# A change to a kernel

A Trainium2 kernel in raw Bass. Each change is traced through the code before it is run; then its result is given, and at the end why.

## The inputs

The reference program's inputs, by name, type and shape:

~~~text
x: float32 [2500, 256]
src: int32 [40000]
dst: int32 [40000]
edge_weight: float32 [40000]
L0_gnn_W0: float32 [256, 256]
L0_gnn_al0: float32 [8, 32]
L0_gnn_ar0: float32 [8, 32]
L0_gnn_b0: float32 [256]
L0_gnn_W1: float32 [256, 256]
L0_gnn_al1: float32 [8, 32]
L0_gnn_ar1: float32 [8, 32]
L0_gnn_b1: float32 [256]
L2_gnn_wn0: float32 [256, 512]
L2_gnn_wr0: float32 [256, 512]
L2_gnn_b0: float32 [512]
L2_gnn_wn1: float32 [512, 256]
L2_gnn_wr1: float32 [512, 256]
L2_gnn_b1: float32 [256]
L2_gnn_wn2: float32 [256, 128]
L2_gnn_wr2: float32 [256, 128]
L2_gnn_b2: float32 [128]
L2_gnn_dw0: float32 [128, 256]
L2_gnn_db0: float32 [256]
L2_gnn_dw1: float32 [256, 512]
L2_gnn_db1: float32 [512]
L2_gnn_dw2: float32 [512, 256]
L2_gnn_db2: float32 [256]
L3_gnn_W: float32 [4, 256, 64]
L3_gnn_a: float32 [4, 1, 128]
~~~

## The kernel

This version passes the check below. Parts that the changes do not touch are left out, as marked.

~~~python
import concourse.bass as bass
from concourse import mybir
from contextlib import ExitStack
P = 128
N = 2500
E = 40000
D = 256
NT = (N + P - 1) // P
NP = NT * P
LAST = N - (NT - 1) * P
NCH = (E + P - 1) // P
NG = (NCH + P - 1) // P
CENTRE = NP // 2
FAR = 1.0e6
BIG = float(2 ** 60)
LO = 2048.0
# ... lines 17 to 21 left out
class Chain:
    def __init__(self, eng, sem):
        self.eng, self.sem, self.base, self.n = eng, sem, 0, 0
    def __call__(self, ins):
        ins.then_inc(self.sem, 1)
        self.n += 1
        return ins
    def wait(self):
        self.eng.wait_ge(self.sem, self.base + self.n)
# ... lines 31 to 36 left out
def build(nc, x, src, dst, ew, gat0, gat1, sage, dec, gat3, out):
    f32, f16, bf16, i32 = mybir.dt.float32, mybir.dt.float16, mybir.dt.bfloat16, mybir.dt.int32
    ALU, ACT, AX = mybir.AluOpType, mybir.ActivationFunctionType, mybir.AxisListType
    ds = bass.ds
    top = ExitStack()
    with top:
        def sb(name, shape, dt, ctx=top):
            return ctx.enter_context(nc.sbuf_tensor(name, shape, dt))
        names = [0]
        used = []
        class Phase(ExitStack):
            def sb(self, name, shape, dt):
                names[0] += 1
                return self.enter_context(nc.sbuf_tensor(f"{name}_{names[0]}", shape, dt))
            def ps(self, name, shape, dt=f32):
                names[0] += 1
                return self.enter_context(nc.psum_tensor(f"{name}_{names[0]}", shape, dt))
            def sem(self, name):
                names[0] += 1
                handle = nc.alloc_semaphore(f"{name}_{names[0]}")
                self.callback(lambda: used.append(handle))
                return handle
            def __exit__(self, *failure):
                done = super().__exit__(*failure)
                if used and failure[0] is None:
                    nc.clear_and_free_semaphores(list(used))
                    nc.all_engine_barrier()
                    used.clear()
                return done
        C = sb("C", [P, NT * NP], f16)
        HB = sb("HB", [P, NT * 264], f32)
        R = sb("R", [P, NT * 528], f32)
        Rh = R[:, :].bitcast(f16)
        ident = sb("ident", [P, P], f32)
        ident16 = sb("ident16", [P, P], f16)
        padneg = sb("padneg", [P, 1], f32)
        eps = sb("eps", [P, 1], f32)
        rdeg = sb("rdeg", [P, NT], f32)
        XB = R[:, 0:NT * D]
        AB = sb("AB", [P, NT * 16], f32)
        hmax = sb("hmax", [P, NT], f32)
# ... lines 78 to 84 stand in the diff
        widx = sb("widx", [P, NG * P], i32, late_)
        ewT = sb("ewT", [P, NG * P], f32, late_)
        srcT = sb("srcT", [P, NG * P], f32, edge)
        dstT = sb("dstT", [P, NG * P], f32, edge)
        keyT = sb("keyT", [P, NG * P], f32, edge)
        wcell = sb("wcell", [P, NG * P], f32, edge)
        late = sb("late", [P, NG * P], f32, edge)
        dum = top.enter_context(nc.semaphore("dum"))
        def hold(eng, sem, value):
            eng.wait_ge(sem, value)
            eng.sem_inc(dum, 1)
        def chunk(value, most):
            return nc.s_assert_within(value, 0, most, skip_runtime_bounds_check_because=
                                      "a range of chunks starts below NCH and is at most NCH or four chunks long")
        def rows_in(eng, dest, dram, sem):
            eng.dma_start(dest[:, 0:(NT - 1) * D].rearrange("p (t f) -> p t f", f=D),
                          dram[0:(NT - 1) * P, :].rearrange("(t p) f -> p t f", p=P)).then_inc(sem, 16)
            eng.dma_start(dest[0:LAST, (NT - 1) * D:NT * D], dram[(NT - 1) * P:N, :]).then_inc(sem, 16)
        with Phase() as ph:
            raw = [ph.sb(f"raw{i}", [P, NG * P], dt) for i, dt in enumerate((i32, i32, f32))]
# ... lines 105 to 118 left out
            pst = [ph.ps(f"pst{i}", [P, P]) for i in range(4)]
            s_xz, s_set, s_in, s_rf, s_t, s_ev, s_lohi, s_all, s_iota, s_z, s_st, s_v = (
                ph.sem(n) for n in ("xz", "set", "in", "rf", "t", "ev", "lohi", "all", "iota", "z", "st", "v"))
            block = ph.enter_context(nc.Block())
            @block.gpsimd
            def _(g):
# ... lines 125 to 128 left out
                g.memset(ident[:, :], 0.0).then_inc(s_z, 1)
# ... lines 130 to 142 left out
                g.tensor_copy(ident16[:, :], ident[:, :]).then_inc(s_z, 1)
# ... lines 144 to 148 left out
            def _(sp):
                sp.wait_ge(s_set, 4)
                full = NCH - 1 - (NG - 1) * P
                for q, a in enumerate((src, dst, ew)):
                    for g in range(NG - 1):
                        sp.dma_start(raw[q][:, g * P:(g + 1) * P],
                                     a[g * P * P:(g + 1) * P * P].rearrange("(c j) -> c j", j=P)).then_inc(s_in, 16)
                    sp.dma_start(raw[q][0:full, (NG - 1) * P:NG * P],
                                 a[(NG - 1) * P * P:(NCH - 1) * P].rearrange("(c j) -> c j", j=P)).then_inc(s_in, 16)
                    sp.dma_start(raw[q][full:full + 1, (NG - 1) * P:(NG - 1) * P + E - (NCH - 1) * P],
                                 a[(NCH - 1) * P:E].rearrange("(c j) -> c j", c=1)).then_inc(s_in, 16)
# ... lines 160 to 165 left out
            def _(pe):
                pe.wait_ge(s_z, 6)
                pe.wait_ge(s_rf, 1)
                for n in range(4 * NG):
# ... lines 170 to 173 left out
                    pe.transpose(pst[n % 4][:, :], a[:, g * P:(g + 1) * P], ident[:, :]).then_inc(s_t, 1)
            @block.vector
            def _(v):
                ch = Chain(v, s_v)
                v.wait_ge(s_in, 16 * 3 * (NG + 1))
# ... lines 179 to 181 left out
                v.scalar_tensor_tensor(key[:, :], rf[0][:, :], float(4096), rf[1][:, :], ALU.mult,
                                       ALU.add).then_inc(s_rf, 1)
# ... lines 184 to 207 left out
                for n in range(4 * NG):
                    q, g = divmod(n, NG)
                    v.wait_ge(s_t, n + 1)
                    if q < 2:
                        v.tensor_scalar((srcT, dstT)[q][:, g * P:(g + 1) * P], pst[n % 4][:, :], -float(CENTRE),
                                        None, ALU.add).then_inc(s_ev, 1)
# ... lines 214 to 271 left out
        with Phase() as ph:
# ... lines 273 to 280 left out
            s_c, s_oh, s_used, s_out, s_same, s_late, s_abs, s_kdone = (
                ph.sem(n) for n in ("c", "oh", "used", "out", "same", "late", "abs", "kd"))
            s_key = [ph.sem(f"key{w}") for w in range(2)]
            s_x = ph.sem("x")
            block = ph.enter_context(nc.Block())
            PERBANK = 4
            NB = NT // PERBANK
# ... lines 288 to 291 left out
            def _(g):
# ... lines 293 to 299 left out
                with g.Fori(0, NT * DR // 2) as j:
                    for w in range(2):
# ... lines 302 to 308 left out
                        g.tensor_tensor(same[:, w, :, :], same[:, w, :, :],
                                        notlater[:, :].unsqueeze(1).to_broadcast([P, 4, P]), ALU.add).then_inc(s_same, 1)
# ... lines 311 to 321 left out
            def _(a):
                a.sem_inc(s_late, 8)
                a.sem_inc(s_kdone, 2)
                with a.Fori(0, NT // 2) as half:
                    for side in range(2):
# ... lines 327 to 340 left out
                        for b in SHARED + OWN:
                            dest = C[:, :].rearrange("p (s d) -> p s d", d=NP)[:, b * PERBANK:(b + 1) * PERBANK, ds(t * P, P)]
                            a.activation(dest, bank(b, side).rearrange("p (s d) -> p s d", d=P), ACT.Copy).then_inc(s_out, 1)
# ... lines 344 to 359 left out
            def _(pe):
                pe.sem_inc(s_used, 4)
                pe.sem_inc(s_out, NB + 1)
                with pe.Fori(0, NT // 2) as half:
                    for side in range(2):
# ... lines 365 to 367 left out
                        def four(i, opening):
                            for u in range(4):
                                pe.wait_ge(s_oh, (before + i) * 8 + u * 2 + 2)
                                for s in range(NT):
                                    b, q = divmod(s, PERBANK)
                                    first_ = opening and u == 0 and q == 0
                                    if first_ and b in [OWN[0]] + SHARED:
                                        pe.wait_ge(s_out, t * NB + 1 + (b in SHARED and 1 + SHARED.index(b)))
# ... lines 376 to 381 left out
        with Phase() as ph:
            s_w = ph.sem("w")
            block = ph.enter_context(nc.Block())
            @block.vector
            def _(v):
                v.scalar_tensor_tensor(widx[:, :], late[:, :], float(OOB), wcell[:, :], ALU.mult, ALU.add).then_inc(s_w, 1)
# ... lines 388 to 396 left out
        def bc(ap, shape):
            return ap.to_broadcast(shape)
        def norm_memory(ph):
            return {**{n: ph.sb(n, [P, w * NT], f32) for n, w in (("st", 6), ("mv", 2), ("sd", 1), ("nmr", 1))},
                    **{n: ph.sem(n) for n in ("s_add", "s_bn", "s_mv", "s_sd", "s_rs")}}
        def norm_vector(v, m, residual=None):
            for t in range(NT):
                tile = XB[:, t * D:(t + 1) * D]
                if residual is not None:
                    v.tensor_tensor(tile, tile, residual[:, t * D:(t + 1) * D], ALU.add).then_inc(m["s_add"], 1)
                    if t:
                        v.wait_ge(m["s_add"], t)
                        v.bn_stats(m["st"][:, (t - 1) * 6:t * 6], XB[:, (t - 1) * D:t * D]).then_inc(m["s_bn"], 1)
                else:
                    v.bn_stats(m["st"][:, t * 6:t * 6 + 6], tile).then_inc(m["s_bn"], 1)
            if residual is not None:
                v.wait_ge(m["s_add"], NT)
                v.bn_stats(m["st"][:, (NT - 1) * 6:NT * 6], tile).then_inc(m["s_bn"], 1)
            v.wait_ge(m["s_bn"], NT)
            for t in range(NT):
                last = v.bn_aggr(m["mv"][:, 2 * t:2 * t + 2], m["st"][:, 6 * t:6 * t + 6])
            last.then_inc(m["s_mv"], 1)
            v.wait_ge(m["s_sd"], 1)
            v.reciprocal(m["sd"][:, :], m["sd"][:, :]).then_inc(m["s_rs"], 1)
            v.wait_ge(m["s_rs"], 1)
            mean = m["mv"][:, :].rearrange("p (t c) -> p t c", c=2)[:, :, 0]
            v.scalar_tensor_tensor(m["nmr"][:, :], mean, -1.0, m["sd"][:, :], ALU.mult, ALU.mult).then_inc(m["s_rs"], 1)
        def norm_scalar(a, m):
            a.wait_ge(m["s_mv"], 1)
            var = m["mv"][:, :].rearrange("p (t c) -> p t c", c=2)[:, :, 1]
            a.activation(m["sd"][:, :], var, ACT.Sqrt, bias=eps[:, 0:1]).then_inc(m["s_sd"], 1)
            a.wait_ge(m["s_rs"], 2)
        def attention(gat, nh, dh, split, norm, sgn, AB, scatter):
            K = D // P
            W2 = D + 2 * nh
            ABv = AB[:, 0:NT * 2 * nh].rearrange("p (t c) -> p t c", c=2 * nh)
            with Phase() as ph:
                Wx = ph.sb("Wx", [P, K, W2], f32)
                av = ph.sb("av", [P, 2, D], f32)
# ... lines 436 to 448 stand in the diff
                    if split:
                        for h in range(nh):
                            sp.dma_start(Wx[:, :, h * dh:(h + 1) * dh],
                                         gat[0][h].rearrange("(k p) f -> p k f", p=P)).then_inc(s_w, 16)
                            for j in range(2):
                                sp.dma_start(av[:, 1 - j, h * dh:(h + 1) * dh],
                                             gat[1][h, :, j * dh:(j + 1) * dh].to_broadcast([P, dh])).then_inc(s_w, 16)
                    else:
                        sp.dma_start(Wx[:, :, 0:D], gat[0].rearrange("(k p) f -> p k f", p=P)).then_inc(s_w, 16)
# ... lines 458 to 469 stand in the diff
                            ch(v.tensor_tensor(prod[:, 2 * k + j, :], Wx[:, k, 0:D], av[:, j, :], ALU.mult))
                    ch.wait()
                    for k in range(K):
                        for j in range(2):
                            last = v.tensor_reduce(Wx[:, k, D + j * nh:D + (j + 1) * nh],
# ... lines 475 to 483 stand in the diff
                        hold(v, s_M, t + 1)
                        v.tensor_copy(xT[:, u, :], psT[u][:, :]).then_inc(s_xT, 1)
                    def result(t, u):
                        hold(v, s_M, t + 3)
                        v.tensor_copy(AB[:, ds(t * 2 * nh, 2 * nh)], psH[u][:, D:W2]).then_inc(s_out, 1)
# ... lines 489 to 499 stand in the diff
                        norm_scalar(a, m_)
                    with a.Fori(0, NT // 2) as i:
                        for u in range(2):
                            t = i * 2 + u
                            hold(a, s_T, t + 1)
                            if norm:
                                a.activation(xn[:, u, :], XB[:, ds(t * D, D)], ACT.Relu, bias=m_["nmr"][:, ds(t, 1)],
                                             scale=m_["sd"][:, ds(t, 1)]).then_inc(s_xn, 1)
                            else:
                                a.activation(xn[:, u, :], HB[:, ds(t * D, D)], ACT.Copy).then_inc(s_xn, 1)
                @block.tensor
                def _(pe):
                    pe.sem_inc(s_T, 2)
                    pe.sem_inc(s_M, 2)
                    pe.wait_ge(s_wx, 1)
                    def turn(t, u):
                        hold(pe, s_xn, t + 1)
                        hold(pe, s_xT, t + 1)
                        for k in range(K):
                            m = pe.transpose(psT[u][:, k * P:(k + 1) * P], xn[:, u, k * P:(k + 1) * P], ident[:, :])
# ... lines 520 to 536 stand in the diff
            VP = HB[:, :].bitcast(f16)[:, 0:NT * S2].rearrange("p (t l c) -> p t l c", l=2, c=S2 // 2)
            TH = NT * nh
            heads = Phase()
            with heads as hp:
                cB = hp.sb("cB", [P, TH], f32)
                cN = None if split else hp.sb("cN", [P, TH], f32)
                F1, F2 = hp.sb("F1", [P, TH], f32), hp.sb("F2", [P, TH], f32)
                TURNED = [t for t in range(NT) if not split or t % 5 in (1, 3)]
                VS = hp.sb("VS", [P, len(TURNED), 2, S2 // 2], f16) if split else None
                with Phase() as ph:
                    U, V = ph.sb("U", [P, TH], f32), ph.sb("V", [P, TH], f32)
                    XC, tt = ph.sb("XC", [P, TH], f32), ph.sb("tt", [P, TH], f32)
                    tt2 = ph.sb("tt2", [P, TH], f32)
                    top1, most = ph.sb("top1", [P, nh + 1], f32), ph.sb("most", [P, nh + 1], f32)
                    kap = ph.sb("kap", [P, 1], f32)
                    F = ph.sb("F", [P, 2, S2], f32)
                    s_vp, s_v, s_top, s_all, s_e, s_ex, s_fac, s_F, s_FV, s_hi, s_lo = (
                        ph.sem(n) for n in ("vp", "v", "top", "all", "e", "ex", "fac", "F", "FV", "hi", "lo"))
                    block = ph.enter_context(nc.Block())
                    th = lambda q: q[:, :].rearrange("p (t h) -> p t h", h=nh)
                    cv, rv = ABv[:, :, 0:nh], ABv[:, :, nh:2 * nh]
                    def side(eng, t, u, w, q, s_done):
                        Fv = F[:, u, :].rearrange("p (h w c) -> p h w c", w=2, c=cw)
                        Ht = HB[:, ds(t * D, D)].rearrange("p (h d) -> p h d", d=dh)
                        qt = q[:, ds(t * nh, nh)].unsqueeze(2)
                        hold(eng, s_lo, t + 1)
                        eng.tensor_tensor(Fv[:, :, w, 0:dh], Ht, qt.to_broadcast([P, nh, dh]), ALU.mult).then_inc(s_done, 1)
                        eng.tensor_copy(Fv[:, :, w, dh:cw], qt).then_inc(s_done, 1)
# ... lines 565 to 573 left out
                    def _(v):
                        ch = Chain(v, s_v)
                        ch(v.tensor_scalar(th(XC), cv, float(sgn), None, ALU.mult))
                        ch(v.tensor_scalar(th(cB), cv, BIG, None, ALU.mult))
                        if not split:
                            ch(v.tensor_scalar(th(cN), cv, -BIG, None, ALU.mult))
                        ch(v.tensor_reduce(top1[:, nh:nh + 1], hmax[:, :], AX.X, ALU.max))
                        ch.wait()
                        ch(v.tensor_scalar(XC[:, TH - nh:TH], XC[:, TH - nh:TH], padneg[:, 0:1], None, ALU.add))
                        ch.wait()
                        ch(v.tensor_reduce(top1[:, 0:nh], XC[:, :].rearrange("p (t h) -> p h t", h=nh), AX.X, ALU.max))
# ... lines 585 to 587 left out
                        A = most[:, 0:nh].unsqueeze(1).to_broadcast([P, NT, nh])
# ... lines 589 to 605 left out
                        v.tensor_scalar(kap[:, :], kap[:, :], TOP * LO, None, ALU.mult).then_inc(s_e, 1)
# ... lines 607 to 616 left out
                        def low(t, u):
                            hold(v, s_hi, t + 1)
                            v.scalar_tensor_tensor(UV[:, ds(t, 1), 1, :], UV[:, ds(t, 1), 0, :], -LO,
                                                   F[:, u, :].unsqueeze(1), ALU.mult, ALU.add).then_inc(s_lo, 1)
# ... lines 621 to 625 left out
                    def _(a):
                        a.wait_ge(s_e, 1)
# ... lines 628 to 636 left out
                        def plain(t, u):
                            if not split:
                                hold(a, s_lo, t + 3)
                                uv = Rh[:, ds(t * 2 * S2, 2 * S2)].rearrange("p (l h w c) -> p l h w c", l=2, w=2, c=cw)
                                vp = HB[:, :].bitcast(f16)[:, ds(t * S2, S2)].rearrange("p (l h c) -> p l h c", l=2, c=cw)
# ... lines 642 to 646 left out
                        if split:
                            a.wait_ge(s_lo, NT + 2)
                            uv = UV.rearrange("p t l (h w c) -> p t l h w c", w=2, c=cw)
                            for n, t in enumerate(TURNED):
                                a.activation(VS[:, n].rearrange("p l (h c) -> p l h c", c=cw), uv[:, t, :, :, 1], ACT.Copy,
                                             scale=-1.0).then_inc(s_vp, 1)
                PARTS = 4 if split else 2
                TP = NT // PARTS
                W = TP * P
                RG = 10
                NB = (RG + 2) // 3
                SG = 4
# ... lines 659 to 661 left out
                assert RG == TP * (2 if split else 1)
                with Phase() as ph:
                    rows = ph.sb("rows", [P, 2, W], f32)
                    Rm = ph.sb("Rm", [P, SG, W], bf16)
                    M = ph.sb("M", [P, SG, W], f16)
                    Mn = ph.sb("Mn", [P, SG, W], f16) if split else None
                    tl = ph.sb("tl", [P, RG, cw if split else 2 * cw], f32)
                    stash = None if split else ph.sb("stash", [P, TP, dh], f32)
                    q1 = ph.sb("q1", [P, TP, cw], f32)
                    rec = ph.sb("rec", [P, TP], f32)
                    if scatter:
                        wi, wv = ([ph.sb(f"{n}{w}", [P, 1], dt) for w in range(2)] for n, dt in (("wi", i32), ("wv", f32)))
                    XW = cw if split else 2 * cw
                    ps = [[ph.ps(f"ps{b}{j}", [P, 3 * 2 * XW]) for j in range(NB)] for b in range(2)]
                    s_row = [ph.sem(f"row{b}") for b in range(2)]
                    s_R, s_M, s_Mn, s_cut, s_P, s_E, s_tl, s_v, s_wc, s_wd = (
                        ph.sem(n) for n in ("R", "M", "Mn", "cut", "P", "E", "tl", "v", "wc", "wd"))
                    block = ph.enter_context(nc.Block())
                    def region(b, r, l0=0, l1=2):
                        return ps[b][r // 3][:, (r % 3) * 2 * XW + l0 * XW:(r % 3) * 2 * XW + l1 * XW]
                    def banks(b, l):
                        for j in range(NB):
                            n = min(3, RG - 3 * j)
                            yield 3 * j, n, ps[b][j][:, 0:n * 2 * XW].rearrange("p (r l c) -> p r l c", l=2, c=XW)[:, :, l, :]
                    ONE = TURNED
                    TWO = [s for s in range(NT) if s not in ONE]
                    def cut(eng, q, s, wait):
                        if s < 0:
# ... lines 690 to 695 stand in the diff
                            for p in range(PARTS):
# ... lines 697 to 703 stand in the diff
                    def parts_in_order(eng, steps, rest):
                        def body(h, opening):
                            for p in range(PARTS):
                                landed(eng, h, p)
                                steps(h, p, 0, SG)
                                before = (h, p - 1) if p else None if opening else (h - 1, PARTS - 1)
                                rest(h, p, before)
                        body(0, True)
                        return body
                    @block.scalar
                    def _(a):
                        def steps(h, p, s0, s1):
                            for s in range(s0, s1):
                                if s in on_act[p]:
                                    cut(a, h * PARTS + p, s - SG, hold)
                                    a.activation(Rm[:, s % SG, :], rows[:, p % 2, :], ACT.Relu,
                                                 bias=cB[:, ds(h + s * nh, 1)]).then_inc(s_R, 1)
                        def evacuate(h, p):
# ... lines 722 to 724 left out
                            for r, n, part in banks(p % 2, 1):
                                ins = a.activation(tl[:, r:r + n, :], part, ACT.Copy, scale=1 / LO)
                            ins.then_inc(s_tl, 1)
# ... lines 728 to 732 left out
                        with a.Fori(1, nh) as h:
                            body(h, False)
                        evacuate(nh - 1, PARTS - 1)
                    @block.vector
                    def _(v):
                        v.sem_inc(s_M, 2 * len(ONE))
# ... lines 739 to 741 left out
                        ch = Chain(v, s_v)
                        def low_part(h, p, s):
                            u = s % SG
                            v.wait_ge(s_cut, (h * PARTS + p) * len(TWO) + TWO.index(s) + 1)
                            Cs = C[:, s * NP + p * W:s * NP + (p + 1) * W]
                            v.tensor_tensor(Mn[:, u, :], Cs, M[:, u, :], ALU.subtract).then_inc(s_Mn, 1)
                        def steps(h, p, s0, s1, between=()):
                            between = list(between)
                            for s in range(s0, s1):
                                g, u = (h * PARTS + p) * NT + s, s % SG
                                Cs = C[:, s * NP + p * W:s * NP + (p + 1) * W]
                                if s in on_act[p]:
                                    v.wait_ge(s_R, compared(h, p, s) + 1)
                                    v.wait_ge(s_P, g + 1)
                                    v.tensor_tensor(M[:, u, :], Rm[:, u, :], Cs, ALU.min).then_inc(s_M if s in ONE else s_cut, 1)
                                else:
                                    v.wait_ge(s_P, g + 1)
                                    v.scalar_tensor_tensor(M[:, u, :], rows[:, p % 2, :], cN[:, ds(h + s * nh, 1)], Cs,
                                                           ALU.is_gt, ALU.mult).then_inc(s_M, 1)
# ... lines 761 to 767 left out
                        def evacuation(h, p):
# ... lines 769 to 772 left out
                            room = HB[:, 0:NT * nh * cw] if split else R[:, :]
                            room = room.rearrange("p (t c) -> p t c", t=NT)
                            held = not split and p == 0
                            o = stash[:, :, :] if held else room[:, p * TP:(p + 1) * TP, ds(h * cw, dh)]
                            def add():
# ... lines 778 to 784 left out
                            def both():
                                ch.wait()
                                v.tensor_tensor(q1[:, :, :], q1[:, :, :], xv, ALU.add).then_inc(s_E, 1)
# ... lines 788 to 814 left out
                    def _(pe):
                        pe.sem_inc(s_P, SG)
                        with pe.Fori(0, nh) as h:
                            for p in range(PARTS):
                                q = h * PARTS + p
                                hold(pe, s_E, q + 1)
                                for s in range(NT):
                                    cut(pe, q, s, lambda eng, sem, value: eng.wait_ge(sem, value))
                                    for r in range(RG):
# ... lines 824 to 829 left out
                                        if split and side and s in TURNED:
                                            m = pe.matmul(region(p % 2, r), C[:, s * NP + p * W + (r % TP) * P:][:, 0:P],
                                                          VS[:, TURNED.index(s), :, ds(h * cw, cw)], start=False, stop=True,
                                                          skip_group_check=True)
                                        if not split:
                                            both = region(p % 2, r).rearrange("p (l c) -> p l c", l=2)
                                            m = pe.matmul(both[:, :, cw:2 * cw], C[:, s * NP + p * W + r * P:][:, 0:P],
                                                          VP[:, s, :, ds(h * cw, cw)], start=False, stop=True,
# ... lines 838 to 859 left out
        def elu(source, dest, bias_dram, nh, twice, around=None, residual=None):
            cw = D // nh + 1
            TB = 4
            BW = TB * D
            NBAT = NT // TB
            with Phase() as ph:
                bias = ph.sb("bias", [P, D], f32)
                e = ph.sb("e", [P, 2, BW], f32)
                s_b, s_v, s_in, s_e, s_ee, s_o = (ph.sem(n) for n in ("b", "v", "in", "e", "ee", "o"))
                block = ph.enter_context(nc.Block())
                rounds = 2 if twice else 1
                y = lambda i: dest[:, i * BW:(i + 1) * BW]
                order = [(i, w) for j in range(0, NBAT + 1, 2) for w in range(rounds) for i in range(j, min(j + 2, NBAT))]
                @block.sync
                def _(sp):
                    if bias_dram is not None:
                        sp.dma_start(bias[:, :], bias_dram.rearrange("(a f) -> a f", a=1).to_broadcast([P, D])).then_inc(s_b, 16)
                if around:
                    around(ph, block, s_in, lambda i: (s_o, order.index((i, rounds - 1)) + 1))
                @block.vector
# ... lines 880 to 902 stand in the diff
                        v.wait_ge(s_e, n + 1)
                        more = residual is not None and w == rounds - 1
                        if more:
# ... lines 906 to 911 stand in the diff
                        v.wait_ge(s_v, n + 1)
                        if more:
                            v.scalar_tensor_tensor(y(i), e[:, n % 2, :], -1.0, y(i), ALU.add, ALU.add).then_inc(s_o, 1)
                        else:
                            v.tensor_tensor(y(i), y(i), e[:, n % 2, :], ALU.add).then_inc(s_o, 1)
                    for n in range(len(order) + 1):
                        late_take = n < len(order) and n and order[n][0] == order[n - 1][0]
                        if n < len(order) and not late_take:
                            take(n)
                        if n:
                            finish(n - 1)
                        if late_take:
                            take(n)
                @block.scalar
                def _(a):
                    for n in range(len(order)):
                        a.wait_ge(s_e, n + 1)
                        a.activation(e[:, n % 2, :], e[:, n % 2, :], ACT.Exp).then_inc(s_ee, 1)
        def load_residual(ph, block, read, done):
            s_z, s_in = ph.sem("z"), ph.sem("rows")
            @block.gpsimd
            def _(g):
# ... lines 934 to 936 left out
                rows_in(g, XB, x, s_in)
                g.wait_ge(s_in, 32)
        attention(gat0[0:3], 8, 32, False, True, 1, AB, True)
        elu(R[:, :], HB, gat0[3], 8, False)
        attention(gat1[0:3], 8, 32, False, False, 1, AB, False)
        elu(R[:, :], HB, gat1[3], 8, False, load_residual)
        late_.close()
        K = D // P
        with Phase() as ph:
            Wl = ph.sb("Wl", [P, K, D], f32)
            xn, xT = ph.sb("xn", [P, 2, D], f32), ph.sb("xT", [P, 2, D], f32)
            m_ = norm_memory(ph)
            psT = [ph.ps(f"psT{u}", [P, D]) for u in range(2)]
            psH = [ph.ps(f"psH{u}", [P, D]) for u in range(2)]
            s_w, s_xn, s_T, s_xT, s_M, s_out = (ph.sem(n) for n in ("w", "xn", "T", "xT", "M", "out"))
            block = ph.enter_context(nc.Block())
            @block.sync
            def _(sp):
                sp.dma_start(Wl[:, :, :], wd.rearrange("(k p c) a -> p k (c a)", p=P, c=D)).then_inc(s_w, 16)
            @block.vector
            def _(v):
                norm_vector(v, m_, residual=HB)
                v.sem_inc(s_out, 2)
                v.sem_inc(s_xT, 2)
                def turned(t, u):
                    hold(v, s_T, t + 3)
                    hold(v, s_M, t + 1)
                    v.tensor_copy(xT[:, u, :], psT[u][:, :]).then_inc(s_xT, 1)
                def result(t, u):
                    hold(v, s_M, t + 3)
                    v.tensor_tensor(XB[:, ds(t * D, D)], XB[:, ds(t * D, D)], psH[u][:, :], ALU.add).then_inc(s_out, 1)
# ... lines 968 to 972 left out
            def _(a):
                norm_scalar(a, m_)
                with a.Fori(0, NT // 2) as i:
                    for u in range(2):
                        t = i * 2 + u
                        hold(a, s_T, t + 1)
                        a.activation(xn[:, u, :], XB[:, ds(t * D, D)], ACT.Relu, bias=m_["nmr"][:, ds(t, 1)],
                                     scale=m_["sd"][:, ds(t, 1)]).then_inc(s_xn, 1)
            @block.tensor
            def _(pe):
                pe.sem_inc(s_T, 2)
                pe.sem_inc(s_M, 2)
                pe.wait_ge(s_w, 16)
                def turn(t, u):
# ... lines 987 to 990 left out
                    m.then_inc(s_T, 1)
                def product(t, u):
# ... lines 993 to 996 left out
                    m.then_inc(s_M, 1)
# ... lines 998 to 1009 left out
        def parts(w, source, scaled):
            SPv = SP[:, 0:NT * 2 * w].rearrange("p (t l c) -> p t l c", l=2, c=w)
            with Phase() as ph:
                PU = 4
                L = ph.sb("L", [P, PU, w], f32)
                lsc = ph.sb("lsc", [P, 1], f32)
                mx, mxa = ph.sb("mx", [P, 1], f32), ph.sb("mxa", [P, 1], f32)
                s_v, s_m, s_a, s_s, s_h, s_L, s_lo = (ph.sem(n) for n in ("v", "m", "a", "s", "h", "L", "lo"))
# ... lines 1018 to 1024 left out
                def _(v):
                    ch = Chain(v, s_v)
                    if scaled:
                        v.tensor_reduce(mx[:, :], source[:, 0:NT * w], AX.X, ALU.max, apply_absolute_value=True).then_inc(s_m, 1)
# ... lines 1029 to 1042 left out
                    with v.Fori(0, NT // PU) as i:
                        for u in range(PU):
                            t = i * PU + u
                            hold(v, s_lo, i * PU + 1)
                            v.tensor_scalar(L[:, u, :], source[:, ds(t * w, w)], lsc[:, 0:1], None, ALU.mult).then_inc(s_L, 1)
                        hold(v, s_L, i * PU + PU)
                        for u in range(PU):
                            t = i * PU + u
                            hold(v, s_h, t + 1)
                            v.scalar_tensor_tensor(SPv[:, ds(t, 1), 1, :], SPv[:, ds(t, 1), 0, :], -LO,
                                                   L[:, u, :].unsqueeze(1), ALU.mult, ALU.add).then_inc(s_lo, 1)
# ... lines 1054 to 1069 left out
        with Phase() as ph:
            m_ = norm_memory(ph)
            s_x, s_n = ph.sem("x"), ph.sem("n")
# ... lines 1073 to 1081 left out
            def _(a):
                norm_scalar(a, m_)
                for t in range(NT):
                    a.activation(HB[:, t * D:(t + 1) * D], XB[:, t * D:(t + 1) * D], ACT.Relu, bias=m_["nmr"][:, t:t + 1],
                                 scale=m_["sd"][:, t:t + 1]).then_inc(s_n, 1)
# ... lines 1087 to 1089 left out
        with Phase() as ph:
# ... lines 1091 to 1097 left out
            xT = ph.sb("xT", [P, 2, 4 * P], f32)
# ... lines 1099 to 1104 left out
            s_c, s_w, s_A, s_tl, s_own, s_mean, s_T, s_xT, s_1, s_hT, s_O, s_out, s_v = (
                ph.sem(n) for n in ("c", "w", "A", "tl", "own", "mean", "T", "xT", "1", "hT", "O", "out", "v"))
# ... lines 1107 to 1111 left out
            def _(sp):
                for j, w in enumerate((wn0, wr0)):
                    sp.dma_start(W0[:, j * K:(j + 1) * K, :], w.rearrange("(k p) f -> p k f", p=P)).then_inc(s_w, 16)
                for j, w in enumerate((wn1, wr1)):
                    sp.dma_start(W1[:, :, j * H1:(j + 1) * H1], w.rearrange("(k p) f -> p k f", p=P)).then_inc(s_w, 16)
                with nc.allow_non_contiguous_dma("a bias of 512 elements, one to a partition"):
                    sp.dma_start(b0c[:, :], b0.rearrange("(f p) -> p f", p=P)).then_inc(s_w, 16)
                sp.dma_start(b1r[:, :], b1.rearrange("(a f) -> a f", a=1).to_broadcast([P, H1])).then_inc(s_w, 16)
            @block.tensor
            def _(pe):
                pe.sem_inc(s_xT, 2)
# ... lines 1123 to 1130 left out
                def turn(t, u):
# ... lines 1132 to 1136 left out
                    m.then_inc(s_T, 1)
# ... lines 1138 to 1151 left out
                def first(t, u):
                    total(t, u)
                    pe.wait_ge(s_w, 16 * 6)
# ... lines 1155 to 1167 left out
            def _(a):
                a.sem_inc(s_T, 2)
# ... lines 1170 to 1177 left out
                def copies(t, u):
                    hold(a, s_T, t + 3)
                    a.activation(xT[:, u, :], psT[:, :], ACT.Copy).then_inc(s_xT, 1)
                    hold(a, s_1, t + 1)
                    hold(a, s_O, t + 1)
                    for f in range(F0):
                        ins = a.activation(hT[:, u, f * P:(f + 1) * P], ps1[:, f * P:(f + 1) * P], ACT.Relu, bias=b0c[:, f:f + 1])
                    ins.then_inc(s_hT, 1)
                def first(t, u):
                    own(t, u)
                    low(t, u)
                    a.wait_ge(s_w, 16 * 6)
# ... lines 1190 to 1195 left out
            def _(v):
                v.sem_inc(s_mean, 2)
                v.sem_inc(s_out, 2)
                def mean(t, u):
                    hold(v, s_tl, t + 1)
                    hold(v, s_xT, t + 1)
                    v.tensor_scalar(rdeg[:, ds(t, 1)], psD[u][:, :], 1.0, None, ALU.max).then_inc(s_v, 1)
                    v.tensor_tensor(xs[:, u, 0:D], psA[u][:, 0:D], tl[:, u, :], ALU.add).then_inc(s_v, 1)
                    hold(v, s_v, t * 4 + 2)
                    v.reciprocal(rdeg[:, ds(t, 1)], rdeg[:, ds(t, 1)]).then_inc(s_v, 1)
                    hold(v, s_v, t * 4 + 3)
                    v.tensor_scalar(xs[:, u, 0:D], xs[:, u, 0:D], rdeg[:, ds(t, 1)], 16 / TOP, ALU.mult, ALU.mult).then_inc(s_mean, 1)
                    v.sem_inc(s_v, 1)
                def results(t, u):
                    hold(v, s_O, t + 3)
                    v.tensor_copy(XB[:, ds(t * H1, H1)], psO[:, 0:H1]).then_inc(s_out, 1)
                    v.tensor_tensor(HB[:, ds(t * H1, H1)], psO[:, H1:2 * H1], b1r[:, :], ALU.add).then_inc(s_out, 1)
                def first(t, u):
                    mean(t, u)
                    v.wait_ge(s_w, 16 * 6)
# ... lines 1216 to 1221 left out
        with Phase() as ph:
            W2 = ph.sb("W2", [P, K, 2 * H2], f32)
# ... lines 1224 to 1226 left out
            xT = ph.sb("xT", [P, 2, D], f32)
# ... lines 1228 to 1230 left out
            s_w, s_A, s_tl, s_x, s_T, s_xT, s_O, s_out, s_v = (
                ph.sem(n) for n in ("w", "A", "tl", "x", "T", "xT", "O", "out", "v"))
            block = ph.enter_context(nc.Block())
            @block.sync
            def _(sp):
                for j, w in enumerate((wn2, wr2)):
                    sp.dma_start(W2[:, :, j * H2:(j + 1) * H2], w.rearrange("(k p) f -> p k f", p=P)).then_inc(s_w, 16)
                sp.dma_start(b2r[:, :], b2.rearrange("(a f) -> a f", a=1).to_broadcast([P, H2])).then_inc(s_w, 16)
            @block.tensor
            def _(pe):
                pe.sem_inc(s_xT, 2)
# ... lines 1242 to 1247 left out
                def turn(t, u):
# ... lines 1249 to 1252 left out
                    m.then_inc(s_T, 1)
# ... lines 1254 to 1259 left out
                def first(t, u):
                    total(t, u)
                    pe.wait_ge(s_w, 16 * 3)
# ... lines 1263 to 1272 left out
            def _(a):
# ... lines 1274 to 1278 left out
                def copy(t, u):
                    hold(a, s_T, t + 1)
                    hold(a, s_O, t + 1)
                    a.activation(xT[:, u, :], psT[u][:, :], ACT.Copy).then_inc(s_xT, 1)
# ... lines 1283 to 1287 left out
            def _(v):
                v.sem_inc(s_x, 2)
                v.sem_inc(s_out, 4)
                def layer(t, u):
                    hold(v, s_tl, t + 1)
                    hold(v, s_xT, t + 1)
                    v.tensor_tensor(xs[:, u, :], psA[u][:, 0:D], tl[:, u, :], ALU.add).then_inc(s_v, 1)
                    hold(v, s_v, t * 2 + 1)
                    v.scalar_tensor_tensor(xs[:, u, :], xs[:, u, :], rdk[:, ds(t, 1)], HB[:, ds(t * D, D)],
                                           ALU.mult, ALU.add).then_inc(s_v, 1)
                    hold(v, s_v, t * 2 + 2)
                    v.tensor_scalar(xs[:, u, :], xs[:, u, :], 0.0, None, ALU.max).then_inc(s_x, 1)
                def results(t, u):
                    hold(v, s_O, t + 3)
                    v.tensor_copy(XB[:, ds(t * H2, H2)], psO[u][:, 0:H2]).then_inc(s_out, 1)
                    v.tensor_tensor(HB[:, ds(t * D, H2)], psO[u][:, H2:2 * H2], b2r[:, :], ALU.add).then_inc(s_out, 1)
                def first(t, u):
                    layer(t, u)
                    v.wait_ge(s_w, 16 * 3)
# ... lines 1307 to 1312 left out
        with Phase() as ph:
# ... lines 1314 to 1320 left out
            xT = ph.sb("xT", [P, 2, H2], f32)
# ... lines 1322 to 1330 left out
            s_w, s_A, s_tl, s_x, s_T, s_xT, s_0, s_h0, s_1, s_h1, s_O, s_out, s_v, s_y = (
                ph.sem(n) for n in ("w", "A", "tl", "x", "T", "xT", "0", "h0", "1", "h1", "O", "out", "v", "y"))
            s_xr = [ph.sem(f"xr{u}") for u in range(2)]
            block = ph.enter_context(nc.Block())
            @block.sync
            def _(sp):
                sp.dma_start(E0[:, :], dw0).then_inc(s_w, 16)
                for w, m in ((E1, dw1), (E2, dw2)):
                    sp.dma_start(w[:, :, :], m.rearrange("(k p) f -> p k f", p=P)).then_inc(s_w, 16)
                with nc.allow_non_contiguous_dma("biases of 768 elements, one to a partition"):
                    for w, m in ((c0, db0), (c1, db1)):
                        sp.dma_start(w[:, :], m.rearrange("(f p) -> p f", p=P)).then_inc(s_w, 16)
                sp.dma_start(c2[:, :], db2.rearrange("(a f) -> a f", a=1).to_broadcast([P, D])).then_inc(s_w, 16)
                with sp.Fori(0, NT // 2) as i:
                    for u in range(2):
                        t = i * 2 + u
                        sp.wait_ge(s_out, t + 1)
# ... lines 1348 to 1358 left out
            def _(pe):
                pe.sem_inc(s_xT, 1)
# ... lines 1361 to 1368 left out
                def turn(t, u):
                    hold(pe, s_x, t + 3)
                    hold(pe, s_xT, t + 1)
                    pe.transpose(psT[:, :], xs[:, u, :], ident[:, :]).then_inc(s_T, 1)
# ... lines 1373 to 1392 left out
                def step(t, i, u, sums=True, layers=True, last=True):
# ... lines 1394 to 1405 left out
                    if not layers and sums:
                        pe.wait_ge(s_w, 16 * 6)
                three_deep(pe, step)
            @block.scalar
            def _(a):
# ... lines 1411 to 1417 left out
                def copy(t, u):
                    hold(a, s_T, t + 1)
                    hold(a, s_0, t + 1)
                    a.activation(xT[:, u, :], psT[:, :], ACT.Copy).then_inc(s_xT, 1)
                def relu0(t, u):
                    hold(a, s_0, t + 3)
                    hold(a, s_1, t + 1)
                    for f in range(G0 // P):
                        ins = a.activation(h0[:, u, f * P:(f + 1) * P], ps0[:, f * P:(f + 1) * P], ACT.Relu, bias=c0[:, f:f + 1])
                    ins.then_inc(s_h0, 1)
                def relu1(t, u):
                    hold(a, s_1, t + 3)
                    hold(a, s_O, t + 1)
                    for f in range(G1 // P):
                        ins = a.activation(h1[:, u, f * P:(f + 1) * P], ps1[u][:, f * P:(f + 1) * P], ACT.Relu, bias=c1[:, f:f + 1])
# ... lines 1433 to 1516 left out
        with Phase() as last:
            xr = last.sb("xr", [P, NT * D], f32)
            s_xr, s_res = last.sem("xr"), last.sem("res")
            def write_result(ph, block, read, done):
                @block.gpsimd
                def _(g):
                    g.dma_start(xr[:, :], xd[:, :]).then_inc(s_xr, 16)
                    TB = 4
# ... lines 1525 to 1550 left out
~~~

## The check

Each version is built for the chip and then run in the instruction-level simulator with its race detector on. The run must end, and the outputs must be finite and agree with the reference within bounds. A version can fail by a data race, a semaphore race, a deadlock, NaN or inf, wrong values, a read of memory that it has not written, or a refusal by the build. The simulator fills memory that was never written with NaN and refuses most reads of bytes that still belong to an earlier tile.

## Change 1, to the kernel above

~~~diff
--- before.py
+++ after.py
@@ -78,7 +78,7 @@
         table = sb("table", [1, 4 * NT], i32)
         wd = nc.dram_tensor("wd", [D * D, 1], f32, kind="Internal").ap()
         xd = nc.dram_tensor("xd", [P, NT * D], f32, kind="Internal").ap()
-        rowd = nc.dram_tensor("rowd", [8, NP], f32, kind="Internal").ap()
+        rowd = nc.dram_tensor("rowd", [NT * 16, P], f32, kind="Internal").ap()
         keyd = nc.dram_tensor("keyd", [NG * P, P], f32, kind="Internal").ap()
         late_ = ExitStack()
         edge = ExitStack()
@@ -436,13 +436,14 @@
                 prod = ph.sb("prod", [P, 2 * K, D], f32)
                 xn = ph.sb("xn", [P, 2, D], f32)
                 xT = ph.sb("xT", [P, 2, D], f32)
-                rT = ph.sb("rT", [nh, NP], f32)
+                blocks = [(b, min(P, NT * 2 * nh - b)) for b in range(0, NT * 2 * nh, P)]
+                rT = ph.sb("rT", [P, len(blocks) * P], f32)
                 m_ = norm_memory(ph) if norm else None
                 psT = [ph.ps(f"psT{u}", [P, D]) for u in range(2)]
                 psH = [ph.ps(f"psH{u}", [P, W2]) for u in range(2)]
-                psR = [ph.ps(f"psR{u}", [nh, P]) for u in range(2)]
-                s_w, s_wx, s_xn, s_T, s_xT, s_M, s_out, s_v, s_rd = (
-                    ph.sem(n) for n in ("w", "wx", "xn", "T", "xT", "M", "out", "v", "rd"))
+                psR = ph.ps("psR", [P, len(blocks) * P])
+                s_tR, s_rT, s_w, s_wx, s_xn, s_T, s_xT, s_M, s_out, s_v, s_rd = (
+                    ph.sem(n) for n in ("tR", "rT", "w", "wx", "xn", "T", "xT", "M", "out", "v", "rd"))
                 block = ph.enter_context(nc.Block())
                 @block.sync
                 def _(sp):
@@ -458,12 +459,15 @@
                         for j in range(2):
                             sp.dma_start(av[:, j, :], gat[1 + j].rearrange("(a h) d -> a (h d)", a=1)
                                          .to_broadcast([P, D])).then_inc(s_w, 16)
-                    sp.wait_ge(s_out, 4 * NT + 8)
-                    sp.dma_start(rowd[0:nh, :], rT[:, :]).then_inc(s_rd, 16)
-                    sp.wait_ge(s_rd, 16)
+                    sp.wait_ge(s_rT, len(blocks))
+                    for n, (b, w) in enumerate(blocks):
+                        sp.dma_start(rowd[b:b + w, :], rT[0:w, n * P:(n + 1) * P]).then_inc(s_rd, 16)
+                    sp.wait_ge(s_rd, 16 * len(blocks))
                 @block.vector
                 def _(v):
                     ch = Chain(v, s_v)
+                    if norm:
+                        norm_vector(v, m_)
                     v.wait_ge(s_w, 16 * (3 * nh if split else 3))
                     for k in range(K):
                         for j in range(2):
@@ -475,9 +479,7 @@
                                                    prod[:, 2 * k + j, :].rearrange("p (h d) -> p h d", d=dh), AX.X,
                                                    ALU.add)
                     last.then_inc(s_wx, 1)
-                    if norm:
-                        norm_vector(v, m_)
-                    v.sem_inc(s_out, 8)
+                    v.sem_inc(s_out, 6)
                     v.sem_inc(s_xT, 2)
                     def turned(t, u):
                         hold(v, s_T, t + 3)
@@ -489,11 +491,14 @@
                         v.tensor_copy(HB[:, ds(t * D, D)], psH[u][:, 0:D]).then_inc(s_out, 1)
                         v.tensor_reduce(hmax[:, ds(t, 1)], psH[u][:, 0:D], AX.X, ALU.max,
                                         apply_absolute_value=True).then_inc(s_out, 1)
-                        v.tensor_scalar(rT[:, ds(t * P, P)], psR[u][:, :], BIG, None, ALU.mult).then_inc(s_out, 1)
                     def step(t, before, u):
                         turned(t, u)
                         result(before, 1 - u)
                     skewed(v, turned, step, result)
+                    for n, (b, w) in enumerate(blocks):
+                        v.wait_ge(s_tR, n + 1)
+                        v.tensor_scalar(rT[0:w, n * P:(n + 1) * P], psR[0:w, n * P:(n + 1) * P], BIG, None, ALU.mult
+                                        ).then_inc(s_rT, 1)
                 @block.scalar
                 def _(a):
                     if norm:
@@ -520,17 +525,17 @@
                         m.then_inc(s_T, 1)
                     def product(t, u):
                         hold(pe, s_xT, t + 3)
-                        hold(pe, s_out, t * 4 + 4)
+                        hold(pe, s_out, t * 3 + 3)
                         for k in range(K):
-                            pe.matmul(psH[u][:, :], xT[:, u, k * P:(k + 1) * P], Wx[:, k, :], start=k == 0, stop=k == K - 1)
-                        for k in range(K):
-                            m = pe.matmul(psR[u][:, :], Wx[:, k, D + nh:W2], xT[:, u, k * P:(k + 1) * P],
-                                          start=k == 0, stop=k == K - 1)
+                            m = pe.matmul(psH[u][:, :], xT[:, u, k * P:(k + 1) * P], Wx[:, k, :], start=k == 0, stop=k == K - 1)
                         m.then_inc(s_M, 1)
                     def step(t, before, u):
                         turn(t, u)
                         product(before, 1 - u)
                     skewed(pe, turn, step, product)
+                    pe.wait_ge(s_out, 3 * NT + 6)
+                    for n, (b, w) in enumerate(blocks):
+                        pe.transpose(psR[0:w, n * P:(n + 1) * P], AB[:, b:b + w], ident[:, :]).then_inc(s_tR, 1)
             cw = dh + 1
             S2 = nh * 2 * cw
             UV = Rh[:, 0:NT * 2 * S2].rearrange("p (t l c) -> p t l c", l=2, c=S2)
@@ -690,6 +695,7 @@
                             q, s = q - 1, s + NT
                         steps, sem = (ONE, s_M) if s in ONE else (TWO, s_Mn)
                         wait(eng, sem, (q + 2) * len(steps) + steps.index(s) + 1)
+                    row_terms = rowd[0:NT * 2 * nh, :].rearrange("(t c) j -> c t j", c=2 * nh)
                     @block.sync
                     def _(sp):
                         with sp.Fori(0, nh) as h:
@@ -697,7 +703,8 @@
                                 if TWO:
                                     hold(sp, s_Mn, (h * PARTS + p + 1) * len(TWO))
                                 sp.wait_ge(s_M, (h * PARTS + p + 1) * len(ONE))
-                                sp.dma_start(rows[:, p % 2, :], rowd[ds(h, 1), p * W:(p + 1) * W].to_broadcast([P, W])
+                                sp.dma_start(rows[:, p % 2, :].rearrange("p (t j) -> p t j", j=P),
+                                             row_terms[ds(h + nh, 1), p * TP:(p + 1) * TP, :].to_broadcast([P, TP, P])
                                              ).then_inc(s_row[p % 2], 16)
                     def landed(eng, h, p):
                         hold(eng, s_row[p % 2], (h * (PARTS // 2) + p // 2 + 1) * 16)
@@ -880,23 +887,26 @@
                 def _(v):
                     if bias_dram is not None:
                         v.wait_ge(s_b, 16)
+                    def heads_of(i):
+                        room = source.rearrange("p (t c) -> p t c", t=NT)[:, i * TB:(i + 1) * TB, 0:nh * cw]
+                        return room.rearrange("p t (h c) -> p t h c", c=cw)[:, :, :, 0:cw - 1]
+                    apart = lambda q: q.rearrange("p (t h c) -> p t h c", c=cw - 1, h=nh)
                     def take(n):
                         i, w = order[n]
+                        if n >= 2:
+                            v.wait_ge(s_o, n - 1)
+                        if w == 0 and bias_dram is None:
+                            for j in range(TB):
+                                ins = v.tensor_scalar(apart(e[:, n % 2, :])[:, j], heads_of(i)[:, j], 0.0, None, ALU.min)
+                            ins.then_inc(s_e, 1)
+                            return
                         if w == 0:
-                            yh = y(i).rearrange("p (t h c) -> p t h c", c=cw - 1, h=nh)
-                            room = source.rearrange("p (t c) -> p t c", t=NT)[:, i * TB:(i + 1) * TB, 0:nh * cw]
-                            src_ = room.rearrange("p t (h c) -> p t h c", c=cw)[:, :, :, 0:cw - 1]
                             for j in range(TB):
-                                if bias_dram is not None:
-                                    v.tensor_tensor(yh[:, j], src_[:, j], bias[:, :].rearrange("p (h c) -> p h c", c=cw - 1),
-                                                    ALU.add).then_inc(s_in, 1)
-                                else:
-                                    v.tensor_copy(yh[:, j], src_[:, j]).then_inc(s_in, 1)
+                                v.tensor_tensor(apart(y(i))[:, j], heads_of(i)[:, j],
+                                                bias[:, :].rearrange("p (h c) -> p h c", c=cw - 1), ALU.add).then_inc(s_in, 1)
                             v.wait_ge(s_in, (i + 1) * TB)
                         else:
                             v.wait_ge(s_o, order.index((i, 0)) + 1)
-                        if n >= 2:
-                            v.wait_ge(s_o, n - 1)
                         v.tensor_scalar(e[:, n % 2, :], y(i), 0.0, None, ALU.min).then_inc(s_e, 1)
                     def finish(n):
                         i, w = order[n]
@@ -906,6 +916,10 @@
                             v.wait_ge(residual[1], 16)
                             v.scalar_tensor_tensor(y(i), y(i), 0.0, residual[0][:, i * BW:(i + 1) * BW], ALU.max,
                                                    ALU.add).then_inc(s_v, 1)
+                        elif w == 0 and bias_dram is None:
+                            for j in range(TB):
+                                ins = v.tensor_scalar(apart(y(i))[:, j], heads_of(i)[:, j], 0.0, -1.0, ALU.max, ALU.add)
+                            ins.then_inc(s_v, 1)
                         else:
                             v.tensor_scalar(y(i), y(i), 0.0, -1.0, ALU.max, ALU.add).then_inc(s_v, 1)
                         v.wait_ge(s_ee, n + 1)
~~~

### Trace

1. The hunks, in order.
- `rowd` grows from [8, NP] to [NT*16, P] = [320, 128].
- `rT` becomes [P, len(blocks)*P]. `psR` becomes one PSUM tensor [P, len(blocks)*P] instead of two [nh, P]. New semaphores `s_tR`, `s_rT`.
- Sync: waits on `s_rT`, one DMA per block into `rowd`, waits on `s_rd`.
- Vector: `norm_vector` moves ahead of the `s_w` wait. The credit on `s_out` goes from 8 to 6.
- Vector: the `rT` write leaves `result`. A loop after `skewed` reads `psR` and writes `rT`.
- Tensor: the `s_out` hold becomes t*3+3, the `psR` matmuls go, and transposes of `AB` into `psR` follow `skewed`.
- `row_terms` is a new view of `rowd`, and the `rows` DMA reads it.
- `elu`: the `s_o` wait moves up, and new branches handle `bias_dram is None`.

2. Numbers. NT = 20, NP = 2560. For nh = 8, NT*2*nh = 320, so `blocks` = [(0,128), (128,128), (256,64)]. `psR` is [128, 384] fp32, 384*4 = 1536 bytes a partition. The Trainium skill, in PSUM — Partial Sum Buffer, gives a bank 2 KiB. If `psR` starts on a bank, all three blocks lie in it. If it starts elsewhere, 1536 bytes cross at most one bank boundary. Two of the three 512-byte blocks then still share a bank: blocks 0 and 1, or blocks 1 and 2. `psT` (1024 bytes, twice), `psH` (272*4 = 1088 bytes, twice) and `psR` are five tensors where there were six.

3. Does `s_out` still guard `psH`? `result` now increments it three times: the `AB` copy, the `HB` copy and the `hmax` reduce. `product(t)` holds for t*3+3.
- t = 0 needs 3, t = 1 needs 6: both met by the credit of 6.
- t = 2 needs 9 = 6 + 3, so result(0) is done, and it read `psH[0]`, the buffer product(2) overwrites.
- t = 10 needs 33 = 6 + 27, results 0 to 8.
- t = 19 needs 60 = 6 + 54, results 0 to 17.
The old form, 8 and t*4+4, had the same two-trip lag. The removed `psR` matmuls took no wait with them, and `s_M` now rides on the last `psH` matmul, which is what `result` reads.

4. Is `AB` complete before the transposes? `pe.wait_ge(s_out, 3 * NT + 6)` is 66, the credit plus all 60 increments. Columns 0 to 319 are written by `tensor_copy(AB[:, ds(t * 2 * nh, 2 * nh)], ...)` for t = 0 to 19. The operand is fp32 SBUF [128, w], the output fp32 PSUM [w, 128] from partition 0, with the fp32 `ident`. Legal, and ordered by that wait.

5. Are TensorE's writes to `psR` kept apart from VectorE's reads? The tensor loop is `pe.transpose(psR[0:w, n * P:(n + 1) * P], ...).then_inc(s_tR, 1)` for n = 0, 1, 2, with no wait between trips. The vector loop is `v.wait_ge(s_tR, n + 1)` and then `tensor_scalar(rT[0:w, ...], psR[0:w, n * P:(n + 1) * P], BIG, ...)`.
- n = 0: VectorE is released at `s_tR` = 1 and reads bytes 0 to 511, partitions 0 to 127. Transpose 1 writes bytes 512 to 1023 on partitions 0 to 127, transpose 2 bytes 1024 to 1535 on partitions 0 to 63. Neither waits on `s_rT`.
- n = 1: released at 2, while transpose 2 may still write quadrants 0 and 1.
- n = 2: released at 3, after all writes.
Each read follows the write of its own bytes, so by address there is no hazard. By bank there is. The same page of the Trainium skill says two engines on one bank and quadrant collide even at disjoint columns, that the hardware does not arbitrate, and that PSUM must be guarded by bank, not by address. The only wait on `s_rT` is on the sync engine. The printed tensor loop is the end of its block, so no line orders read 0 before transpose 1, or read 1 before transpose 2. With either placement from step 2, one such pair shares a bank. This is an unordered TensorE write against a VectorE read: a PSUM bank conflict, in the first `attention` call.

6. The store of `rT`. `sp.wait_ge(s_rT, len(blocks))` is 3, all three writes. Block 2 writes `rT[0:64, 256:384]` and the DMA reads exactly `rT[0:w, ...]`, so partitions 64 to 127 there are never read. Rows 0 to 319 of `rowd` are each written once. The three DMAs share `s_rd`, and the single wait is for the full 48, which only all three can meet.

7. The `rows` read. Row r = t*16 + c of `rowd` holds column r of `AB` times BIG, over the 128 nodes of tile t. `row_terms[c, t, j]` is that row. The old `rT` came from `Wx[:, k, D + nh:W2]`, which is c = nh + h in `AB`, and `ds(h + nh, 1)` picks it: c = 8 for h = 0, 15 for h = 7. With PARTS = 2, TP = 10 and W = 1280, p = 1 reads t = 10 to 19, highest row 319. Shapes are [P, 10, 128] on both sides, and the store finished at `s_rd` = 48 in an earlier phase.

8. The moved `norm_vector`. It reads `XB` and waits on `s_sd`, which ScalarE gives after `s_mv`; neither depends on `s_w`. The `Wx` products still stand behind `v.wait_ge(s_w, ...)`. TensorE waits on `s_wx`, which comes later but without a cycle. The lines that load `XB` are left out; `s_w` in the printed code counts only weight DMAs, so the move drops no guard on `XB`.

9. `elu` with a bias, the two printed early calls. The wait `s_o >= n - 1` now precedes the adds: take(2) needs finish(0), issued earlier in the loop, and take(4) needs finish(2). `e[:, n % 2]` stays guarded. `s_in` still counts TB per batch, 4 to 20.

10. `elu` without a bias. `take` writes `e` from `heads_of(i)` and increments `s_e` once; `finish` writes `y(i)` and increments `s_v` once, so the counts n + 1 hold. `s_in` is no longer incremented on this path, and `around` receives it as `read`. The printed part of `write_result` does not wait on it. The calls that pass no bias, and the rest of `write_result` and `load_residual`, are left out. With `more` true and w = 0, `y(i)` would be read unwritten; whether such a call exists is not shown.

11. Weighing. Steps 6, 7 and 9 close on printed lines; steps 3 and 4 also rest on `skewed`, whose definition is left out. Step 10 is open only on unseen lines and lies late in the kernel. Step 5 is missing an order on every schedule and comes in the first `attention` phase, before any `elu`. The forecast is a data race: the read of one block of `psR` against the transpose of the next block into the same bank.

Verdict before the run: it fails with a data race (chance of passing: 22 in 100).

### Result

The version failed with a data race.

~~~text
PsumBankConflict: PSUM bank conflict (core 0): DVE READ(psR_73) and the earlier PE WRITE(psR_73) both use PSUM bank 4, partitions 0-31, and nothing orders them: the earlier instruction is PE instruction #7375 and engine DVE is only synchronized with PE instructions through #7373.
Prior Instruction I-2046 :  PE Matmult out=[dt.float32@psR_73_set+256:[[384, 64], [1, 128]]] in=[dt.float32@ident_set:[[128, 128], [1, 128]], dt.float32@AB_set+256:[[320, 128], [1, 64]]] start_tensor_calc=True stop_tensor_calc=True is_transpose=True tile_size=(128, 64) tile_position=(0, 0)  update:S[tR_74]++1
Current Instruction I-1840 : DVE TensorScalarPtr wait:S[tR_74]>=1 out=[dt.float32@rT_59_set:[[384, 128], [1, 128]]] in=[dt.float32@psR_73_set:[[384, 128], [1, 128]], 1152921504606847000] op0=AluOpType.mult reverse0=False op1=AluOpType.bypass reverse1=False apply_transpose=False is_tensor_scalar_addr=False is_scalar_tensor_tensor=False is_tensor_tensor_scan=False negate_second_output=False  update:S[rT_75]++1
~~~

## Trying a fix

Step 5 found it: in bank 4, `psR_73`'s block-0 read, released by `S[tR_74]>=1`, is ordered only after PE #7373; #7375 is block 2's transpose, at `psR_73_set+256`. Every read must follow all transposes, so the vector wait takes `len(blocks)`.

~~~diff
--- before.py
+++ after.py
@@ -497,5 +497,5 @@
                     skewed(v, turned, step, result)
                     for n, (b, w) in enumerate(blocks):
-                        v.wait_ge(s_tR, n + 1)
+                        v.wait_ge(s_tR, len(blocks))
                         v.tensor_scalar(rT[0:w, n * P:(n + 1) * P], psR[0:w, n * P:(n + 1) * P], BIG, None, ALU.mult
                                         ).then_inc(s_rT, 1)
~~~

With three blocks every read of `psR` now waits for `s_tR` = 3, which only all three transposes supply, so no TensorE write to that bank remains unordered. The transposes wait on `s_out`, which VectorE completes before this loop, so no cycle arises; counts and space are unchanged. The remaining risk is a fault hidden behind the first one, chiefly in `elu` without a bias (step 10), whose callers are left out. A pass is likely. Chance of passing: 82 in 100.

The patched version passed the check.

The run confirms the cause and shows no second fault; the patched version was not run on a chip. The patch cures the fault. It gives up any read of a block before the last transpose; the shared bank forbids only a read that can overlap a transpose on the same quadrants. "Every read must follow all transposes" is too strong: a TensorE wait for `s_rT` to reach n before transpose n would also order them.

## Why change 1 failed

The deciding rule comes from the Trainium skill, PSUM — Partial Sum Buffer: guard PSUM by bank and quadrant, not by address. Before the change each parity had its own `psR[u]`, read behind `s_M` and rewritten behind `s_out`. A chip would be harmed too where a read overlaps a later transpose in time (not run): by that page, the overlap raises `PSUM_COLLISION`, status 1004, and colliding reads mostly return wrong data.

The trace in hindsight. Step 5 decided it, and the bank rule it applied holds. It listed transpose 2 on partitions 0 to 63 as unordered with read 0, the pair the message names; its summary stressed the adjacent pairs. The message settles step 2's doubt on placement: blocks 0 and 2 share one bank, and so does block 1 between them. Steps 8 and 10 rested on left-out lines, the `XB` load and the `elu` calls without bias. The patched version changes one wait and leaves those parts as they were, and the check finds no fault there.

To carry over. When a change lets several TensorE outputs share a PSUM bank, in one tensor or in several, and another engine reads them piece by piece, check that each read is ordered against every access by a different engine to that bank and quadrant, not only the write of its own columns.
